# A change to a kernel

A Trainium2 kernel in raw Bass. Each change is traced through the code before it is run; then its result is given, and at the end why.

## The inputs

The reference program's inputs, by name, type and shape:

~~~text
x: float32 [32, 128, 128]
ctx_1024: float32 [32, 128, 128]
L0_attn_wq: float32 [16, 128, 8]
L0_attn_bq: float32 [16, 1, 8]
L0_attn_wk: float32 [16, 128, 8]
L0_attn_bk: float32 [16, 1, 8]
L0_attn_wv: float32 [16, 128, 8]
L0_attn_bv: float32 [16, 1, 8]
L0_attn_wo: float32 [128, 128]
L0_attn_bo: float32 [128]
L0_xattn_Wk: float32 [8, 8]
L0_xattn_Wq: float32 [8, 8]
L0_xattn_Wv: float32 [8, 8]
L0_xattn_Wo: float32 [128, 128]
L0_ffn_W1: float32 [512, 128]
L0_ffn_b1: float32 [512]
L0_ffn_W2: float32 [128, 512]
L0_ffn_b2: float32 [128]
~~~

## The kernel

This version passes the check below. Parts that the changes do not touch are left out, as marked.

~~~python
import struct
from contextlib import ExitStack
import concourse.bass as bass
from concourse import mybir
F32 = mybir.dt.float32
F16 = mybir.dt.float16
BF16 = mybir.dt.bfloat16
I16 = mybir.dt.int16
ALU = mybir.AluOpType
ACT = mybir.ActivationFunctionType
AXX = mybir.AxisListType.X
AX2 = mybir.AxisListType.XY
RMAX = bass.bass_isa.ReduceOp.max
B, S, D, H, E = 32, 128, 128, 16, 8
FF = 512
HALVES = 2
HH = H // HALVES
HQ = 4
PAIR = 2 * S
PAIRS = B // 2
SCALE = float(E) ** -0.5
EPS = 1e-5
NTERM = 3
GROUPS = 4
GROUPS_HALF = GROUPS // HALVES
GROUP_ROWS = 32
MAX_AT = GROUP_ROWS - 1
ROW_STEP = 4
MROW = 256.0
MROW_PAIR = struct.unpack("<f", struct.pack("<HH", 0x5C00, 0x5C00))[0]
Q_PARTS = (0, 0, 1)
K_PARTS = (0, 1, 0)
MAGIC = 12582912.0
NAMES = ("sq", "sk", "cq", "ck")
NHC = FF // 128
CH = 1024
NCH = B * S // CH
NU = NCH * NHC
NG = B // 4
RNG, TOP, SC, INV, ZR, ZU, ZP, LO, HI, OUT, ROUT, EOUT = range(12)
INT_TOP = 32000.0
PIECES = [(0, CH // 2), (CH // 2, CH // 2)] + [(c * CH, CH) for c in range(1, NCH)]
NP = len(PIECES)
INVERSE_AT, X_SCALES, H_SCALES = 5, 12, 17
DVE_PIECES = 3
DVE_ALONE = (1, 3, 5, 7)
MAKERS = ([u for u in range(NU) if u not in DVE_ALONE], list(DVE_ALONE))
INT_ORDER = [u for c in range(NCH) for u in sorted(range(c * NHC, (c + 1) * NHC), key=lambda u: u not in DVE_ALONE)]
LEAD_PAIRS = 6
ORDER = [("S", i) for i in range(LEAD_PAIRS)]
for _i in range(PAIRS - LEAD_PAIRS):
    ORDER += [("C", _i), ("S", LEAD_PAIRS + _i)]
ORDER += [("C", _i) for _i in range(PAIRS - LEAD_PAIRS, PAIRS)]
RING = 4
LOADS = 2
TASKS = 2 * B
FIRST_SLOT, LAST_SLOT = -5, TASKS + 3
QK_AT, V_AT, CK_AT, FILL_AT, VC_AT, BIAS_AT = 5, 4, 5, 4, 3, -1
XT_AT, XN_AT, CT_AT, CN_AT = 8, 3, 9, 6
Q_AT = 6
XT_LATER_AT, CQ_AT, X1_TURNED = 11, 8, 8
CROSS_RING_AT = (1, 3, 5, 11)
LEAD_SLOTS = 2
EXT_AT = [(4 * i, 4) for i in range(B // 4 - 1)] + [(B - 4, 2), (B - 2, 2)]
NEXT = len(EXT_AT)
EXT_SLOTS = {TASKS - 2: (0, 1), TASKS - 1: (2, 3), TASKS: (4, 5), TASKS + 1: (6,), TASKS + 2: (7,)}
class Task:
    def __init__(self, kind, m, pos):
        self.kind, self.m, self.pos = kind, m, pos
        self.pair, self.half = divmod(m, 2)
        self.ring = self.pair % RING
        self.par, self.place = pos % 2, pos % 4
    @property
    def q(self):
        return "sq" if self.kind == "S" else "cq"
    @property
    def k(self):
        return "sk" if self.kind == "S" else "ck"
SEQ = [Task(kind, 2 * i + half, 2 * at + half) for at, (kind, i) in enumerate(ORDER) for half in range(2)]
S_POS = {t.m: t.pos for t in SEQ if t.kind == "S"}
C_POS = {t.m: t.pos for t in SEQ if t.kind == "C"}
S_FIRST = {S_POS[2 * i]: i for i in range(PAIRS)}
C_FIRST = {C_POS[2 * i]: i for i in range(PAIRS)}
def task(k):
    return SEQ[k] if 0 <= k < TASKS else None
LATE_STATS = TASKS - 2
def late_stats(k):
    return task(k - 4) if k <= LATE_STATS else None
def outputs(k):
    if k <= LATE_STATS:
        places = [k - 5]
    elif k == LATE_STATS + 1:
        places = [k - 5, k - 4]
    else:
        places = [k - 4]
    return [task(p) for p in places if task(p) is not None]
def tasks_to(k):
    return min(max(k + 1, 0), TASKS)
def s_to(k):
    return sum(p <= k for p in S_POS.values())
def k_pair(k):
    return S_FIRST.get(k + QK_AT)
def q_pair(k):
    i = S_FIRST.get(k + Q_AT)
    if i is not None and i >= LEAD_PAIRS:
        return i
    i = S_FIRST.get(k + QK_AT)
    return i if i is not None and i < LEAD_PAIRS else None
def xT_pairs(k):
    ahead = [(i, XT_AT if i < LEAD_PAIRS else XT_LATER_AT) for i in range(LOADS, PAIRS)]
    return [i for i, at in ahead if S_POS[2 * i] - at == k]
def cq_pairs(k):
    free = [C_POS[2 * (i - 2)] - FILL_AT + 1 if i > 1 else FIRST_SLOT for i in range(PAIRS)]
    return [i for i in range(PAIRS) if max(C_POS[2 * i] - CQ_AT, S_POS[2 * i] + X1_TURNED, free[i]) == k]
def projections_at(k):
    found = (q_pair(k), k_pair(k), S_FIRST.get(k + V_AT), C_FIRST.get(k + CK_AT))
    return next((i for i in found if i is not None), None)
def over_slots(slot):
    for k in range(FIRST_SLOT, LAST_SLOT + 1):
        slot(k)
def decoder_layer(nc, xT, xN, cT, cN, wq, wk, wv, bq, bk, bv, woT_u, bo, Wk, Wq, Wv, woT_x,
                  w1T, b1, w2T, b2, out):
    with ExitStack() as ctx:
        def sb(name, shape, dt=F32):
            return ctx.enter_context(nc.sbuf_tensor(name, shape, dt))
        def sem(name):
            return ctx.enter_context(nc.semaphore(name))
# ... lines 128 to 141 left out
        minus_half = sb("minus_half", [128, 1])
        w1_sb, w2_sb = sb("w1_sb", [128, FF]), sb("w2_sb", [128, FF])
        w1_q, w2_q = sb("w1_q", [128, FF], BF16), sb("w2_q", [128, FF], BF16)
# ... lines 145 to 165 left out
        def v_aug(kind, ring, half):
            at = (2 * ring + half) * v_tile
            return v_words[kind][:, at:at + v_tile].rearrange("p (h c) -> p h c", h=H)
        def v_places(words_, i, first, count):
            return words_.rearrange("p (b i j c) -> p b i j c", i=2, j=4, c=32)[:, :, i, :, first:first + count]
        def v_pair(kind, ring):
            return v_words[kind][:, 2 * ring * v_tile:2 * (ring + 1) * v_tile]
# ... lines 173 to 182 left out
        x2_all = sb("x2_all", [128, B, D])
        x2_ext = sb("x2_ext", [128, 2, NEXT])
        hT = arena_h[:, :].rearrange("p (c t) -> p c t", c=NHC)
        hq = arena_q[:, :].bitcast(BF16).rearrange("p (c t) -> p c t", c=NHC)
        xqT = sb("xqT", [128, B * S], BF16)
        x_word = [sb(f"x_word{i}", [128, CH], I16) for i in range(2)]
        x_int = [sb(f"x_int{i}", [128, CH], BF16) for i in range(2)]
        ext = [sb(f"ext{i}", [128, 2]) for i in range(2)]
        top, top_diag = [sb(f"top{i}", [2, 1]) for i in range(2)], [sb(f"top_diag{i}", [2, 2]) for i in range(2)]
        qs = [sb(f"quant{i}", [128, 12]) for i in range(2)]
        h_ext = sb("h_ext", [128, 2, NU + 1])
        y_out = [sb(f"y_out{i}", [128, 4, D]) for i in range(4)]
        o_stats, o_mv = sb("o_stats", [128, 8, 6]), [sb(f"o_mv{i}", [128, 4, 2]) for i in range(4)]
        o_root, minus_col = [sb(f"o_root{i}", [128, 4, 4]) for i in range(4)], sb("minus_col", [128, 1])
        ident_out = sb("ident_out", [128, 128])
        ps = ctx.enter_context(nc.psum_tensor("ps", [128, 8 * 512], F32))
        def bank(i, n=1):
            return ps[:, 512 * i:512 * (i + n)]
        ps_s1 = bank(0, 2)
        ps_s2 = bank(2, 2)
        ps_u = bank(4)
        ps_t = bank(5)
        ps_x = bank(6)
        ps_o = ps_t[:, 2 * S:3 * S]
        ps_p = bank(7)
        ps_ext = bank(7)
        w_q, w_k, w_v, w_b = sem("wq_landed"), sem("wk_landed"), sem("wv_landed"), sem("bq_bk_landed")
        w_out, w_cross, w_ffn = sem("w_out_landed"), sem("w_cross_landed"), sem("w_ffn_landed")
# ... lines 211 to 214 left out
        s_stacks = {kind: [sem(f"stacks_{name}{i}_landed") for i in range(RING)] for kind, name in (("S", "self"), ("C", "cross"))}
# ... lines 216 to 224 left out
        w_ready, w_step, dve_step = sem("w_abs_ready"), sem("w_quant_step"), sem("dve_step")
# ... lines 226 to 236 left out
        split_done = {n: sem(f"split_{n}") for n in NAMES}
        xb, vc, mm = sem("x_bias_done"), sem("v_ctx_done"), sem("min_max_done")
        f_ext, f_et, f_top, f_all = (sem("extremes_done"), sem("extremes_turned"), sem("extremes_diagonal"),
                                     sem("extremes_shared"))
        w_magic, w_ints = sem("w_magic_done"), sem("w_ints_done")
        w_turned, w_diag, w_shared = sem("w_abs_turned"), sem("w_abs_diagonal"), sem("w_abs_shared")
        f_xm, f_xi, f_xt, f_xo = (sem("x_words_done"), sem("x_int_done"), sem("x_int_turned"), sem("xqT_done"))
        f_h, f_g, f_mx = sem("ffn1_done"), sem("gelu_done"), sem("h_extreme_done")
        f_hm, f_hd, f_hi = sem("h_words_act"), sem("h_words_dve"), sem("h_int_done")
        f_out, f_zr, f_ru = sem("out_scale_done"), sem("zero_point_done"), sem("out_root_unit_done")
        f_lh, q_step, f_xp = sem("h_bounds_done"), sem("pool_scale_step"), sem("x_int_pool_done")
        f_b, f_id, f_y = sem("x2_bias_done"), sem("ident_out_done"), sem("ffn2_done")
        f_bs, f_ag, f_ve, f_rx, f_sh = (sem("o_stats_done"), sem("o_mean_var_done"), sem("o_var_eps_done"),
                                        sem("o_root_done"), sem("o_shift_done"))
        f_za, f_zd = sem("o_normalised_act"), sem("o_normalised_dve")
        block = ctx.enter_context(nc.Block())
        def made_before(u):
            return MAKERS[u in DVE_ALONE].index(u)
        def h_words(u, first=0, count=CH):
            j = made_before(u)
            if j < 2:
                place = xqT[:, (2 * (u in DVE_ALONE) + j) * CH:][:, 0:CH].bitcast(I16)
            else:
                c, hc = divmod(MAKERS[u in DVE_ALONE][j - 2], NHC)
                place = hT[:, hc, c * CH:(c + 1) * CH].bitcast(I16)[:, 0:CH]
            return place[:, first:first + count]
        def low_words(tile):
            return tile.bitcast(mybir.dt.int16).rearrange("p (t w) -> p t w", w=2)[:, :, 0]
        def out_order(tile):
            return tile.rearrange("p (h e) -> p e h", h=H)
        def by_group(tile):
            return tile.rearrange("p (e g a) -> p g e a", g=GROUPS, a=HQ)
        def in_groups(tile):
            return tile.rearrange("p (g e a) -> p g e a", g=GROUPS, a=HQ)
        def need(eng, semaphore, count):
            if count > 0:
                eng.wait_ge(semaphore, count)
        def landed(i, ring, each=16):
            return (i // ring + 1) * each
        def stacks_landed(name, i):
            return s_stacks["S" if name[0] == "s" else "C"][i % RING], landed(i, RING, 2 * 16 * NTERM)
        def split(eng, name, full, i):
            hi, lo = parts[name][i % 2][:, 0, :], parts[name][i % 2][:, 1, :]
            if i > 1:
                eng.wait_ge(*stacks_landed(name, i - 2))
            eng.tensor_tensor(hi, full, zero_col[:, 0:1].broadcast_to([128, PAIR]), ALU.add).then_inc(split_hi[name], 1)
            eng.wait_ge(split_hi[name], i + 1)
            eng.tensor_tensor(lo, full, hi, ALU.subtract).then_inc(split_done[name], 1)
        @block.sync
        def _(sp):
            def load_xT(i):
                if i >= LOADS:
                    sp.wait_ge(pvv, i - LOADS + 1)
                sp.dma_start(xT_in[i % LOADS][:, :], xT[:, i * PAIR:(i + 1) * PAIR]).then_inc(s_xT[i % LOADS], 16)
            def load_xN(i):
                if i >= RING:
                    sp.wait_ge(xb, i - RING + 1)
                sp.dma_start(xN_in[i % RING][:, :, :],
                             xN[2 * i:2 * i + 2].rearrange("b s d -> s b d")).then_inc(s_xN[i % RING], 16)
            def load_cT(i):
                if i >= LOADS:
                    sp.wait_ge(pck, i - LOADS + 1)
                sp.dma_start(cT_in[i % LOADS][:, :], cT[:, i * PAIR:(i + 1) * PAIR]).then_inc(s_cT[i % LOADS], 16)
            def load_cN(i):
                if i >= LOADS:
                    sp.wait_ge(vc, i - LOADS + 1)
                sp.dma_start(cN_in[i % LOADS][:, :, :],
                             cN[2 * i:2 * i + 2].rearrange("b s d -> s b d")).then_inc(s_cN[i % LOADS], 16)
            def fill(name, which, i):
                sp.wait_ge(split_done[name], i + 1)
                for t, part in enumerate(which):
                    sp.dma_start(stack[name][i % RING][t::ROW_STEP, :, :],
                                 parts[name][i % 2][:, part, :]).then_inc(stacks_landed(name, i)[0], 16)
            def ring_free(pos, i):
                if i >= RING:
                    sp.wait_ge(p2, 2 * pos[2 * (i - RING) + 1] + 2)
# ... lines 313 to 318 left out
            def setup_loads():
                for dst, src in ((bv_sb, bv), (wo_self, woT_u), (bo_wide, bo.partition_broadcast(128))):
                    sp.dma_start(dst[:, :], src).then_inc(w_out, 16)
                load_xN(0)
            def ffn_loads():
                sp.dma_start(w1_sb[:, :], w1T).then_inc(w_ffn, 16)
                sp.dma_start(w2_sb[:, :].rearrange("p (c n) -> p c n", c=NHC),
                             w2T.rearrange("(c p) n -> p c n", p=128)).then_inc(w_ffn, 16)
                sp.dma_start(b1_sb[:, :], b1).then_inc(w_ffn, 16)
                sp.dma_start(b2_wide[:, :], b2.partition_broadcast(128)).then_inc(w_ffn, 16)
# ... lines 329 to 359 left out
            for g in range(NG):
                if g < NG - 1:
                    sp.wait_ge(f_za, g + 1)
                else:
                    sp.wait_ge(f_zd, 1)
                sp.dma_start(out[4 * g:4 * g + 4].rearrange("b s d -> s b d"), y_out[g % 4][:, :, :]).then_inc(s_out[g % 4], 16)
            for i in range(4):
                sp.wait_ge(s_out[i], 16 * (NG // 4))
        @block.gpsimd
        def _(pool):
# ... lines 370 to 374 left out
            pool.memset(minus_col[:, :], -1.0)
            pool.memset(magic_col[:, :], MAGIC).then_inc(columns, 1)
            pool.memset(ident[:, :], 0.0)
            pool.memset(head_mask[:, :, :], 1.0).then_inc(mask_step, 1)
# ... lines 379 to 386 left out
            def v_ones(words_):
                for i in range(2):
                    last = pool.memset(v_places(words_, i, 16 * i + E, E), 1.0)
                last.then_inc(v_ready, 1)
            rest = v_words["S"][:, 2 * v_tile:]
# ... lines 392 to 395 left out
            def blocks():
# ... lines 397 to 407 left out
                pool.tensor_tensor(bv_wide[:, :], bv_sb[:, 0:1].broadcast_to([128, 128]),
                                   zero_col[:, 0:1].broadcast_to([128, 128]), ALU.add).then_inc(blks, 1)
            def cross_ring(r):
                pool.memset(v_pair("C", r), 0.0).then_inc(v_zeroed, 1)
                pool.memset(stack_words["ck"][r], MROW_PAIR)
                pool.memset(stack_words["cq"][r], 0.0).then_inc(c_cleared, 1)
                pool.wait_ge(v_zeroed, 2 + r)
                v_ones(v_pair("C", r))
            def slot(k):
                for v in outputs(k):
                    pool.wait_ge(ag, v.pos + 1)
                    pool.tensor_tensor(var_eps[v.par][:, :], mean_var[v.place][:, 1:2], eps_col[:, :], ALU.add).then_inc(ve, 1)
                    pool.wait_ge(ve, v.pos + 1)
                    need(pool, xn, v.pos - 3)
                    pool.tensor_tensor(rstd[v.place][:, :], var_eps[v.par][:, :], minus_half[:, :], ALU.pow).then_inc(rq, 1)
                i = S_FIRST.get(k + FILL_AT)
                if i:
# ... lines 425 to 430 left out
                if i is not None:
# ... lines 432 to 436 left out
                    pool.tensor_tensor(x_bias[i % RING][:, :, :], xN_in[i % RING][:, :, :],
                                       bias_self[:, :].unsqueeze(1).broadcast_to([128, 2, D]), ALU.add).then_inc(xb, 1)
                i = C_FIRST.get(k + VC_AT)
                if i is not None:
# ... lines 441 to 465 left out
            for i in range(DVE_PIECES, NP):
# ... lines 467 to 469 left out
                pool.tensor_scalar(x_int[i % 2][:, 0:n], x_word[i % 2][:, 0:n], qs[0][:, HI:HI + 1],
                                   qs[0][:, LO:LO + 1], ALU.min, ALU.max).then_inc(f_xp, 1)
            def x2_bias(c):
                t = x2_all[:, c * 8:(c + 1) * 8, :]
                pool.tensor_tensor(t, t, b2_wide[:, :].unsqueeze(1).broadcast_to([128, 8, D]),
                                   ALU.add).then_inc(f_b, 1)
            for c in range(NCH):
                pool.wait_ge(f_xi, DVE_PIECES)
                pool.wait_ge(f_xp, NP - DVE_PIECES)
                x2_bias(c)
            def out_scale():
                c = lambda n: qs[1][:, n:n + 1]
                pool.wait_ge(dve_step, X_SCALES + 3)
                pool.tensor_scalar(c(SC), c(RNG), 1e-8, None, ALU.max).then_inc(q_step, 1)
                pool.wait_ge(q_step, 1)
                pool.tensor_tensor(c(OUT), c(SC), w_scale[:, 1:2], ALU.mult).then_inc(f_out, 1)
                pool.wait_ge(f_zr, 1)
                pool.tensor_scalar(c(ZU), c(ZR), -MAGIC, -128.0, ALU.add, ALU.add).then_inc(q_step, 1)
                pool.wait_ge(q_step, 2)
                pool.tensor_scalar(c(ZP), c(ZU), -128.0, 127.0, ALU.max, ALU.min).then_inc(q_step, 1)
                pool.wait_ge(q_step, 3)
                pool.tensor_scalar(c(LO), c(ZP), -1.0, -128.0, ALU.mult, ALU.add)
                pool.tensor_scalar(c(HI), c(ZP), -1.0, 127.0, ALU.mult, ALU.add).then_inc(f_lh, 1)
                pool.wait_ge(f_ru, 1)
                pool.tensor_tensor(ident_out[:, :], ident[:, :], c(ROUT).broadcast_to([128, 128]), ALU.mult).then_inc(f_id, 1)
                pool.tensor_tensor(c(EOUT), c(ROUT), c(ROUT), ALU.mult).then_inc(q_step, 1)
                pool.wait_ge(q_step, 4)
                pool.tensor_tensor(c(EOUT), c(EOUT), eps_col[:, :], ALU.mult).then_inc(q_step, 1)
            out_scale()
            for g in range(NG):
                r = o_root[g % 4]
                mv = o_mv[g % 4]
                if g == 0:
                    pool.wait_ge(q_step, 5)
                pool.wait_ge(f_ag, 4 * (g + 1))
                if g >= 4:
                    pool.wait_ge(f_za, g - 3)
                pool.tensor_tensor(r[:, 0, :], mv[:, :, 1], qs[1][:, EOUT:EOUT + 1].broadcast_to([128, 4]), ALU.add).then_inc(f_ve, 1)
                pool.tensor_tensor(r[:, 3, :], mv[:, :, 0], minus_col[:, 0:1].broadcast_to([128, 4]), ALU.mult)
                pool.wait_ge(f_ve, g + 1)
                pool.tensor_tensor(r[:, 1, :], r[:, 0, :], minus_half[:, 0:1].broadcast_to([128, 4]), ALU.pow).then_inc(f_rx, 1)
                pool.wait_ge(f_rx, g + 1)
                pool.tensor_tensor(r[:, 2, :], r[:, 3, :], r[:, 1, :], ALU.mult).then_inc(f_sh, 1)
        @block.scalar
        def _(act):
# ... lines 515 to 518 left out
            for j, w in enumerate((Wk, Wq, Wv)):
                act.dma_start(small_w[:, j, :], w.unsqueeze(0).broadcast_to([H, E, E])).then_inc(w_cross, 16)
            def slot(k):
                a, z, w, v, nxt = task(k), task(k - 1), task(k - 2), task(k - 6), task(k + 1)
# ... lines 523 to 580 left out
                if k == 3:
                    act.wait_ge(w_step, 3)
                    for j, w in enumerate((w1_sb, w2_sb)):
                        act.activation(w[:, :], w[:, :], ACT.Identity, bias=magic_col[:, :],
                                       scale=w_inv[:, j:j + 1]).then_inc(w_magic, 1)
                if v is not None and v.kind == "S":
                    if w is None:
                        act.wait_ge(tx, v.m + 1)
                    need(act, split_done["cq"], v.pair - RING + 1)
                    act.copy(cq_full[v.ring][:, v.half * S:v.half * S + S], ps_x[:, 2 * S:3 * S]).then_inc(txe, 1)
            over_slots(slot)
            act.preload_act_table(ACT.Gelu)
            def x_to_words(i):
                at, n = PIECES[i]
                if i >= 2:
                    act.wait_ge(f_xi, i - 1)
                act.activation(x_word[i % 2][:, 0:n], x2_all[:, :, :].rearrange("p b d -> p (b d)")[:, at:at + n],
                               ACT.Copy, scale=qs[0][:, INV:INV + 1]).then_inc(f_xm, 1)
            def xqT_out(i):
                at, n = PIECES[i]
                act.wait_ge(f_xt, i + 1)
                act.copy(xqT[:, at:at + n], bank(i % 2).bitcast(BF16)[:, 0:n]).then_inc(f_xo, 1)
            def gelu(u, tok, src):
                c, hc = divmod(u, NHC)
                act.activation(hT[:, hc, tok], src, ACT.Gelu, bias=b1_sb[:, hc:hc + 1],
                               scale=qs[0][:, OUT:OUT + 1]).then_inc(f_g, 1)
            act.wait_ge(dve_step, INVERSE_AT)
            x_to_words(0)
            x_to_words(1)
            xqT_out(0)
            xqT_out(1)
            act.wait_ge(dve_step, X_SCALES)
            for i in range(2):
                act.wait_ge(f_h, i + 1)
                gelu(0, slice(i * 512, (i + 1) * 512), bank(2 + i))
            x_to_words(2)
            for u in range(1, NU):
                c, hc = divmod(u, NHC)
                act.wait_ge(f_h, u + 2)
                gelu(u, slice(c * CH, (c + 1) * CH), bank(2 + 2 * (u % 3), 2))
                if hc == 1 and c == 0:
                    x_to_words(3)
                if hc == 0 and 1 <= c < NCH - 2:
                    x_to_words(c + 3)
                if hc == 1 and c + 1 < NCH:
                    xqT_out(c + 2)
            act.preload_act_table_set("natural_log_exp_and_others")
            act.wait_ge(dve_step, X_SCALES + INVERSE_AT)
            def h_to_words(u):
                c, hc = divmod(u, NHC)
                h = hT[:, hc, c * CH:(c + 1) * CH]
                need(act, f_hm, made_before(u) - 1)
                act.activation(h_words(u), h, ACT.Copy, scale=qs[1][:, INV:INV + 1]).then_inc(f_hm, 1)
            def o_norm(g):
                r = o_root[g % 4]
                act.wait_ge(f_sh, g + 1)
                if g >= 4:
                    act.wait_ge(s_out[g % 4], 16 * (g // 4))
                for b in range(4):
                    last = act.activation(out_order(y_out[g % 4][:, b, :]),
                                          bank(g)[:, b * D:(b + 1) * D].rearrange("p (e h) -> p e h", h=H), ACT.Identity,
                                          bias=r[:, 2, b:b + 1], scale=r[:, 1, b:b + 1])
                last.then_inc(f_za, 1)
            for u in range(NU):
                if u not in DVE_ALONE:
# ... lines 646 to 649 left out
        def _(dve):
# ... lines 651 to 659 left out
            def pair_0():
                dve.wait_ge(b_turned, 1)
                dve.tensor_copy(bqk_sb[:, :], ps_t[:, 0:2]).then_inc(b_ready, 1)
                dve.wait_ge(columns, 1)
                for i, (name, full) in enumerate((("sq", q_full), ("sk", k_full))):
                    dve.wait_ge(eqk, i + 1)
                    split(dve, name, full[:, :], 0)
                dve.memset(stack_words["sk"][1], MROW_PAIR)
                dve.memset(stack_words["sq"][1], 0.0).then_inc(cleared, 1)
                dve.wait_ge(masks, 1)
                dve.tensor_copy(ident_b[:, :], ident[:, :])
            def folded_weights():
                dve.wait_ge(pe_setup, 1)
                dve.tensor_tensor(bias_self[:, :], ps_t[:, 0:D], bo_wide[:, :], ALU.add)
                dve.tensor_copy(g_cross[:, :], ps_t[:, D:2 * D])
                dve.tensor_copy(wo_cross[:, :], ps_t[:, 2 * D:3 * D]).then_inc(folded, 1)
            def weight_extremes():
                dve.wait_ge(w_ffn, 16 * 4)
                for j, w in enumerate((w1_sb, w2_sb)):
                    dve.tensor_reduce(w_abs[:, j:j + 1], w[:, :], AXX, ALU.max, apply_absolute_value=True).then_inc(w_ready, 1)
            quantised = [0]
            def own_step(ins):
                quantised[0] += 1
                ins.then_inc(w_step, 1)
                dve.wait_ge(w_step, quantised[0])
            def weight_top():
                dve.wait_ge(w_turned, 1)
                own_step(dve.tensor_reduce(w_top[:, :], ps_t[0:2, 2 * S:3 * S], AXX, ALU.max))
                dve.tensor_scalar(w_top_diag[:, :], ident[0:2, 0:2], w_top[:, 0:1], None, ALU.mult).then_inc(w_diag, 1)
            def weight_scale():
                dve.wait_ge(w_shared, 1)
                own_step(dve.tensor_scalar(w_scale[:, :], ps_t[:, 3 * S:3 * S + 2], 1.0 / 127.0, 1e-8, ALU.mult, ALU.max))
            def weight_ints():
                for j, (w, q) in enumerate(((w1_sb, w1_q), (w2_sb, w2_q))):
                    dve.wait_ge(w_magic, j + 1)
                    dve.tensor_scalar(q[:, :], low_words(w[:, :]), -127.0, 127.0, ALU.max, ALU.min).then_inc(w_ints, 1)
            def x2_extremes(i):
                first, count = EXT_AT[i]
                rows = x2_all[:, first:first + count, :]
                dve.wait_ge(xn, C_POS[first + count - 1] + 1)
                dve.tensor_reduce(x2_ext[:, 0, i:i + 1], rows, AX2, ALU.max).then_inc(mm, 1)
                dve.tensor_reduce(x2_ext[:, 1, i:i + 1], rows, AX2, ALU.min, negate=True).then_inc(mm, 1)
            def slot(k):
                b, w, x, late = task(k + 2), task(k - 2), task(k - 3), late_stats(k)
                def statistics(t):
                    dve.wait_ge(yy, t.pos + 1)
                    dve.bn_stats(stats[t.par][:, :], y_sb[t.place][:, :]).then_inc(bs, 1)
                def mean_variance(t):
                    dve.wait_ge(bs, t.pos + 1)
                    dve.bn_aggr(mean_var[t.place][:, :], stats[t.par][:, :]).then_inc(ag, 1)
                def new_x(t):
                    dve.wait_ge(rq, t.pos + 1)
                    if t.kind == "S":
                        dst, src = in_groups(x1_all[:, t.m, :]), by_group(y_sb[t.place][:, :])
                    else:
                        dst, src = x2_all[:, t.m, :], y_sb[t.place][:, :]
                    dve.tensor_scalar(dst, src, mean_var[t.place][:, 0:1], rstd[t.place][:, :],
                                      ALU.subtract, ALU.mult).then_inc(xn, 1)
                def maximum(half):
                    if b is None:
                        return
                    dve.wait_ge(p1, 2 * b.pos + (half + 1))
                    dve.tensor_reduce(neg_max[b.par][:, HH * half:HH * half + HH],
                                      ps_s1.rearrange("p (h k) -> p h k", h=HH), AXX, ALU.max,
                                      negate=True).then_inc(mx, 1)
                if k == -5:
                    pair_0()
                maximum(0)
                if w is not None:
                    u = ps_t[:, 0:2 * S].rearrange("p (h c) -> p h c", c=16)
                    dve.wait_ge(tu, w.pos + 1)
                    dve.reciprocal(r_sum[:, :], u[:, :, E]).then_inc(rs, 1)
                if late is not None:
                    statistics(late)
                if k > LATE_STATS:
                    for t in outputs(k):
                        new_x(t)
                if w is not None:
                    dve.wait_ge(rs, w.pos + 1)
                    dve.tensor_tensor(att[:, :, :], u[:, :, 0:E], r_sum[:, :].unsqueeze(2).broadcast_to([128, H, E]),
                                      ALU.mult).then_inc(an, 1)
                if k == 1:
                    folded_weights()
                if k == 2:
# ... lines 744 to 750 left out
                if x is not None:
                    if w is None:
                        dve.wait_ge(oo, x.pos + 1)
                    if x.kind == "S":
                        if x.half == 0:
                            dve.wait_ge(xb, x.pair + 1)
                        dst, own, residual = y_sb[x.place][:, :], ps_o, x_bias[x.ring][:, x.half, :]
                    else:
                        dst, own, residual = (by_group(y_sb[x.place][:, :]), by_group(ps_o),
                                              in_groups(x1_all[:, x.m, :]))
                    dve.tensor_tensor(dst, own, residual, ALU.add).then_inc(yy, 1)
                if k <= LATE_STATS:
                    for t in outputs(k):
                        new_x(t)
                if late is not None:
                    mean_variance(late)
                if k >= LATE_STATS and x is not None:
                    statistics(x)
                    mean_variance(x)
                if k == 4:
                    weight_ints()
                for i in EXT_SLOTS.get(k, ()):
                    x2_extremes(i)
            over_slots(slot)
            step = [0]
            def own(ins):
                step[0] += 1
                ins.then_inc(dve_step, 1)
                dve.wait_ge(dve_step, step[0])
            def shared_extremes(i):
                dve.wait_ge(f_et, i + 1)
                own(dve.tensor_reduce(top[i][:, :], ps_ext[0:2, 0:128], AXX, ALU.max))
                dve.tensor_scalar(top_diag[i][:, :], ident[0:2, 0:2], top[i][:, 0:1], None, ALU.mult).then_inc(f_top, 1)
                dve.wait_ge(f_all, i + 1)
            def scales(i):
                q, e = qs[i], ps_ext[:, 128:130]
                c = lambda n: q[:, n:n + 1]
                step[0] += 1
                dve.tensor_scalar(c(RNG), e[:, 0:1], e[:, 1:2], 1.0 / 255.0, ALU.add, ALU.mult).then_inc(dve_step, 1)
                own(dve.tensor_scalar(c(TOP), e[:, 0:1], e[:, 1:2], 1.0 / INT_TOP, ALU.max, ALU.mult))
                own(dve.scalar_tensor_tensor(out=c(TOP), in0=c(RNG), scalar=1e-8, in1=c(TOP), op0=ALU.max, op1=ALU.max))
                own(dve.reciprocal(c(INV), c(TOP)))
                if i == 1:
                    dve.tensor_scalar(c(ZR), e[:, 1:2], c(INV), MAGIC, ALU.mult, ALU.add).then_inc(f_zr, 1)
                    dve.wait_ge(f_out, 1)
                    dve.reciprocal(c(ROUT), c(OUT)).then_inc(f_ru, 1)
                    return
                own(dve.tensor_scalar(c(SC), c(RNG), 1e-8, None, ALU.max))
                own(dve.tensor_scalar(c(ZR), e[:, 1:2], c(INV), MAGIC, ALU.mult, ALU.add))
                own(dve.tensor_scalar(c(ZU), c(ZR), -MAGIC, -128.0, ALU.add, ALU.add))
                own(dve.tensor_scalar(c(ZP), c(ZU), -128.0, 127.0, ALU.max, ALU.min))
                own(dve.tensor_scalar(c(LO), c(ZP), -1.0, -128.0, ALU.mult, ALU.add))
                own(dve.tensor_scalar(c(HI), c(ZP), -1.0, 127.0, ALU.mult, ALU.add))
                own(dve.tensor_tensor(c(OUT), c(SC), w_scale[:, i:i + 1], ALU.mult))
            x2_extremes(NEXT - 1)
            dve.wait_ge(mm, 2 * NEXT)
            dve.tensor_reduce(ext[0][:, :], x2_ext[:, :, :], AXX, ALU.max).then_inc(f_ext, 1)
            shared_extremes(0)
            scales(0)
            assert step[0] == X_SCALES
            def x_ints(i):
                n = PIECES[i][1]
                dve.wait_ge(f_xm, i + 1)
                if i >= 2:
                    dve.wait_ge(f_xt, i - 1)
                dve.tensor_scalar(x_int[i % 2][:, 0:n], x_word[i % 2][:, 0:n], qs[0][:, LO:LO + 1],
                                  qs[0][:, HI:HI + 1], ALU.max, ALU.min).then_inc(f_xi, 1)
            def h_extremes(col, h):
                dve.wait_ge(f_g, col + 1)
                dve.tensor_reduce(h_ext[:, 0, col:col + 1], h, AXX, ALU.max).then_inc(f_mx, 1)
                dve.tensor_reduce(h_ext[:, 1, col:col + 1], h, AXX, ALU.min, negate=True).then_inc(f_mx, 1)
            x_ints(0)
            x_ints(1)
            for i in range(2):
                h_extremes(i, hT[:, 0, i * 512:(i + 1) * 512])
            x_ints(2)
            for u in range(1, NU):
                c, hc = divmod(u, NHC)
                h_extremes(u + 1, hT[:, hc, c * CH:(c + 1) * CH])
            dve.wait_ge(f_mx, 2 * (NU + 1))
            dve.tensor_reduce(ext[1][:, :], h_ext[:, :, :], AXX, ALU.max).then_inc(f_ext, 1)
            shared_extremes(1)
            scales(1)
            def own_words(u):
                c, hc = divmod(u, NHC)
                need(dve, f_hd, made_before(u) - 1)
                dve.tensor_scalar(h_words(u), hT[:, hc, c * CH:(c + 1) * CH], qs[1][:, INV:INV + 1], None, ALU.mult).then_inc(f_hd, 1)
            def h_ints(u, first=0, count=CH):
                c, hc = divmod(u, NHC)
                tok = slice(c * CH + first, c * CH + first + count)
                if u in DVE_ALONE:
                    dve.wait_ge(f_hd, DVE_ALONE.index(u) + 1)
                else:
                    dve.wait_ge(f_hm, made_before(u) + 1)
                dve.tensor_scalar(hq[:, hc, tok], h_words(u, first, count), qs[1][:, LO:LO + 1], qs[1][:, HI:HI + 1],
                                  ALU.max, ALU.min).then_inc(f_hi, 1)
            def o_sums(g):
                dve.wait_ge(f_y, g + 1)
                if g >= 2:
                    dve.wait_ge(f_ag, 4 * (g - 1))
                for b in range(4):
                    dve.bn_stats(o_stats[:, 4 * (g % 2) + b, :], bank(g)[:, b * D:(b + 1) * D]).then_inc(f_bs, 1)
                if g >= 4:
                    dve.wait_ge(f_sh, g - 3)
                for b in range(4):
                    dve.wait_ge(f_bs, 4 * g + b + 1)
                    dve.bn_aggr(o_mv[g % 4][:, b, :], o_stats[:, 4 * (g % 2) + b, :]).then_inc(f_ag, 1)
            for c in range(NCH - 1):
                units = INT_ORDER[c * NHC:(c + 1) * NHC]
# ... lines 860 to 862 left out
                if c == 0:
                    dve.wait_ge(f_lh, 1)
                for u in units:
                    h_ints(u)
                if c >= 1:
                    o_sums(2 * c - 2)
                    o_sums(2 * c - 1)
            assert step[0] == H_SCALES
            for half in range(2):
                for u in INT_ORDER[(NCH - 1) * NHC:]:
                    h_ints(u, half * (CH // 2), CH // 2)
                if half == 0:
                    o_sums(NG - 4)
                    o_sums(NG - 3)
            o_sums(NG - 2)
            o_sums(NG - 1)
            g = NG - 1
            dve.wait_ge(f_rx, NG)
            dve.wait_ge(s_out[g % 4], 16 * (g // 4))
            for b in range(4):
                last = dve.tensor_scalar(out_order(y_out[g % 4][:, b, :]),
                                         bank(g)[:, b * D:(b + 1) * D].rearrange("p (e h) -> p e h", h=H),
                                         o_mv[g % 4][:, b, 0:1], o_root[g % 4][:, 1, b:b + 1], ALU.subtract, ALU.mult)
            last.then_inc(f_zd, 1)
        @block.tensor
        def _(pe):
            def turn_bqk():
                pe.wait_ge(columns, 1)
                pe.wait_ge(w_b, 32)
                for j in range(2):
                    last = pe.matmul(ps_t[:, j:j + 1], bqk_row[0:1, j, :], one_cell[0:1, 0:1], start=True, stop=True,
                                     skip_group_check=True)
                last.then_inc(b_turned, 1)
            def setup_products():
                pe.wait_ge(blks, 1)
                pe.wait_ge(b_ready, 1)
                pe.matmul(ps_t[:, 0:D], bv_wide[:, :], wo_self[:, :], start=True, stop=True, skip_group_check=True)
                pe.matmul(ps_t[:, D:2 * D], blk_k[:, :], blk_q[:, :].rearrange("p (g a e) -> p g e a", g=GROUPS, a=HQ),
                          start=True, stop=True, skip_group_check=True)
                pe.matmul(ps_t[:, 2 * D:3 * D], blk_v[:, :], wo_raw[:, :], start=True, stop=True,
                          skip_group_check=True).then_inc(pe_setup, 1)
            def slot(k):
                b, a, z, w, x, v, nxt = (task(k + 2), task(k), task(k - 1), task(k - 2), task(k - 3), task(k - 6),
                                         task(k + 1))
                def operands(t):
                    tok = slice(t.half * S, t.half * S + S)
                    return stack[t.q][t.ring][:, :, tok], stack[t.k][t.ring][:, :, tok]
# ... lines 910 to 956 left out
                def projections(k):
# ... lines 958 to 976 left out
                    if kk is not None:
# ... lines 978 to 980 left out
                        pe.matmul(ps_p[:, PAIR:2 * PAIR], wk_g[:, :], xT_in[kk % LOADS][:, :], start=True, stop=True,
                                  skip_group_check=True).then_inc(pqk, 2 if q == kk else 1)
                    if vv is not None:
                        if vv == 0:
# ... lines 985 to 989 left out
                    if ck is not None:
# ... lines 991 to 993 left out
                        pe.matmul(ps_p[:, 0:PAIR], g_cross[:, :], cT_in[ck % LOADS][:, :], start=True, stop=True,
                                  skip_group_check=True).then_inc(pck, 1)
                def last_read_of_turns():
                    if task(k - 7) is not None and task(k - 7).kind == "S":
                        pe.wait_ge(txe, s_to(k - 7))
                    else:
                        need(pe, tae, tasks_to(k - 3))
# ... lines 1001 to 1015 left out
                if x is not None:
# ... lines 1017 to 1019 left out
                    pe.matmul(ps_o, attT[:, :], (wo_self if x.kind == "S" else wo_cross)[:, :],
                              start=True, stop=True, skip_group_check=True).then_inc(oo, 1)
                if w is not None:
                    if z is None:
# ... lines 1024 to 1037 left out
                if w is not None:
# ... lines 1039 to 1043 left out
                    if w.pos == 0:
                        pe.wait_ge(w_diag, 1)
                        pe.matmul(ps_t[:, 3 * S:3 * S + 2], ones_2[:, :], w_top_diag[:, :], start=True, stop=True,
                                  skip_group_check=True).then_inc(w_shared, 1)
                if v is not None and v.kind == "S":
                    pe.wait_ge(xn, v.pos + 1)
# ... lines 1050 to 1053 left out
            def turn_x(i):
                if i < DVE_PIECES:
                    pe.wait_ge(f_xi, i + 1)
                else:
                    pe.wait_ge(f_xp, i - DVE_PIECES + 1)
                if i >= 2:
                    pe.wait_ge(f_xo, i - 1)
                for b in range(PIECES[i][1] // S):
                    last = pe.transpose(bank(i % 2).bitcast(BF16)[:, b * S:(b + 1) * S],
                                        x_int[i % 2][:, b * S:(b + 1) * S], ident_b[:, :])
                last.then_inc(f_xt, 1)
            def share_extremes(i):
                pe.wait_ge(f_ext, i + 1)
                pe.transpose(ps_ext[0:2, 0:128], ext[i][:, :], ident[:, :]).then_inc(f_et, 1)
                pe.wait_ge(f_top, i + 1)
                pe.matmul(ps_ext[:, 128:130], ones_2[:, :], top_diag[i][:, :], start=True, stop=True,
                          skip_group_check=True).then_inc(f_all, 1)
            share_extremes(0)
            pe.wait_ge(w_ints, 2)
            turn_x(0)
            turn_x(1)
            for u in range(NU):
                c, hc = divmod(u, NHC)
                if u >= 3:
                    pe.wait_ge(f_g, u - 1)
                for i in range(2):
                    pe.wait_ge(f_xo, i + 1 if u == 0 else c + 2)
                    last = pe.matmul(bank(2 + 2 * (u % 3) + i), w1_q[:, hc * 128:(hc + 1) * 128],
                                     xqT[:, c * CH + i * 512:c * CH + (i + 1) * 512], start=True, stop=True)
                    if u == 0 or i == 1:
                        last.then_inc(f_h, 1)
                if hc == 1 and c < NCH - 1:
                    turn_x(c + 2)
            pe.wait_ge(f_g, NU + 1)
            share_extremes(1)
            def residual(g):
                pe.wait_ge(f_b, g // 2 + 1)
                pe.matmul(bank(g), ident_out[:, :], x2_all[:, 4 * g:4 * g + 4, :].rearrange("p b d -> p (b d)"),
                          start=True, stop=False, skip_group_check=True)
            pe.wait_ge(f_id, 1)
            pe.wait_ge(f_g, NU + 1)
            residual(0)
            residual(1)
            for g in range(NG):
                c = g // 2
                pe.wait_ge(f_hi, (c + 1) * NHC if g < NG - 1 else NU + NHC)
                for b in range(4):
                    for hc in range(NHC):
                        tok = (4 * g + b) * S
                        last = pe.matmul(bank(g)[:, b * D:(b + 1) * D], hq[:, hc, tok:tok + S],
                                         w2_q[:, hc * D:(hc + 1) * D], start=False, stop=(hc == NHC - 1),
                                         skip_group_check=True)
                last.then_inc(f_y, 1)
                if g + 2 < NG:
                    residual(g + 2)
def kernel(**inputs):
# ... lines 1110 to 1116 left out
    def by_e(v):
        return v.reshape(*v.shape[:-1], H, E).swapaxes(-1, -2).reshape(v.shape)
# ... lines 1119 to 1142 left out
    args = [nc.dram_tensor(n, v.shape, _mybir.dt.from_np(v.dtype), kind="ExternalInput").ap()
            for n, v in arrays.items()]
    out = nc.dram_tensor("out_dram", (B, S, D), _mybir.dt.float32, kind="ExternalOutput").ap()
# ... lines 1146 to 1149 left out
~~~

## The check

Each version is built for the chip and then run in the instruction-level simulator with its race detector on. The run must end, and the outputs must be finite and agree with the reference within bounds. A version can fail by a data race, a semaphore race, a deadlock, NaN or inf, wrong values, a read of memory that it has not written, or a refusal by the build. The simulator fills memory that was never written with NaN and refuses most reads of bytes that still belong to an earlier tile.

## Change 1, to the kernel above

~~~diff
--- before.py
+++ after.py
@@ -37,12 +37,12 @@
 NCH = B * S // CH
 NU = NCH * NHC
 NG = B // 4
-RNG, TOP, SC, INV, ZR, ZU, ZP, LO, HI, OUT, ROUT, EOUT = range(12)
+RNG, TOP, SC, INV, ZR, ZU, LO, HI, OUT, ROUT, EOUT = range(11)
 INT_TOP = 32000.0
 PIECES = [(0, CH // 2), (CH // 2, CH // 2)] + [(c * CH, CH) for c in range(1, NCH)]
 NP = len(PIECES)
-INVERSE_AT, X_SCALES, H_SCALES = 5, 12, 17
-DVE_PIECES = 3
+INVERSE_AT, X_SCALES, H_SCALES = 5, 11, 16
+DVE_PIECES = 2
 DVE_ALONE = (1, 3, 5, 7)
 MAKERS = ([u for u in range(NU) if u not in DVE_ALONE], list(DVE_ALONE))
 INT_ORDER = [u for c in range(NCH) for u in sorted(range(c * NHC, (c + 1) * NHC), key=lambda u: u not in DVE_ALONE)]
@@ -84,6 +84,7 @@
 def task(k):
     return SEQ[k] if 0 <= k < TASKS else None
 LATE_STATS = TASKS - 2
+SUM_AHEAD = TASKS + 2
 def late_stats(k):
     return task(k - 4) if k <= LATE_STATS else None
 def outputs(k):
@@ -189,7 +190,7 @@
         x_int = [sb(f"x_int{i}", [128, CH], BF16) for i in range(2)]
         ext = [sb(f"ext{i}", [128, 2]) for i in range(2)]
         top, top_diag = [sb(f"top{i}", [2, 1]) for i in range(2)], [sb(f"top_diag{i}", [2, 2]) for i in range(2)]
-        qs = [sb(f"quant{i}", [128, 12]) for i in range(2)]
+        qs = [sb(f"quant{i}", [128, 11]) for i in range(2)]
         h_ext = sb("h_ext", [128, 2, NU + 1])
         y_out = [sb(f"y_out{i}", [128, 4, D]) for i in range(4)]
         o_stats, o_mv = sb("o_stats", [128, 8, 6]), [sb(f"o_mv{i}", [128, 4, 2]) for i in range(4)]
@@ -484,12 +485,11 @@
                 pool.wait_ge(q_step, 1)
                 pool.tensor_tensor(c(OUT), c(SC), w_scale[:, 1:2], ALU.mult).then_inc(f_out, 1)
                 pool.wait_ge(f_zr, 1)
-                pool.tensor_scalar(c(ZU), c(ZR), -MAGIC, -128.0, ALU.add, ALU.add).then_inc(q_step, 1)
+                pool.tensor_scalar(c(ZU), c(ZR), -1.0, MAGIC, ALU.mult, ALU.add).then_inc(q_step, 1)
                 pool.wait_ge(q_step, 2)
-                pool.tensor_scalar(c(ZP), c(ZU), -128.0, 127.0, ALU.max, ALU.min).then_inc(q_step, 1)
+                pool.tensor_scalar(c(LO), c(ZU), 0.0, -255.0, ALU.min, ALU.max).then_inc(q_step, 1)
                 pool.wait_ge(q_step, 3)
-                pool.tensor_scalar(c(LO), c(ZP), -1.0, -128.0, ALU.mult, ALU.add)
-                pool.tensor_scalar(c(HI), c(ZP), -1.0, 127.0, ALU.mult, ALU.add).then_inc(f_lh, 1)
+                pool.tensor_scalar(c(HI), c(LO), 1.0, 255.0, ALU.mult, ALU.add).then_inc(f_lh, 1)
                 pool.wait_ge(f_ru, 1)
                 pool.tensor_tensor(ident_out[:, :], ident[:, :], c(ROUT).broadcast_to([128, 128]), ALU.mult).then_inc(f_id, 1)
                 pool.tensor_tensor(c(EOUT), c(ROUT), c(ROUT), ALU.mult).then_inc(q_step, 1)
@@ -501,6 +501,12 @@
                 mv = o_mv[g % 4]
                 if g == 0:
                     pool.wait_ge(q_step, 5)
+                if g == NG - 1:
+                    pool.wait_ge(f_ve, g + 1)
+                    for b in (0, 2):
+                        pool.tensor_tensor(r[:, 1, b:b + 2], r[:, 0, b:b + 2], minus_half[:, 0:1].broadcast_to([128, 2]),
+                                           ALU.pow).then_inc(f_rx, 1)
+                    break
                 pool.wait_ge(f_ag, 4 * (g + 1))
                 if g >= 4:
                     pool.wait_ge(f_za, g - 3)
@@ -592,7 +598,9 @@
             act.preload_act_table(ACT.Gelu)
             def x_to_words(i):
                 at, n = PIECES[i]
-                if i >= 2:
+                if i - 2 >= DVE_PIECES:
+                    act.wait_ge(f_xp, i - 1 - DVE_PIECES)
+                elif i >= 2:
                     act.wait_ge(f_xi, i - 1)
                 act.activation(x_word[i % 2][:, 0:n], x2_all[:, :, :].rearrange("p b d -> p (b d)")[:, at:at + n],
                                ACT.Copy, scale=qs[0][:, INV:INV + 1]).then_inc(f_xm, 1)
@@ -618,12 +626,10 @@
                 c, hc = divmod(u, NHC)
                 act.wait_ge(f_h, u + 2)
                 gelu(u, slice(c * CH, (c + 1) * CH), bank(2 + 2 * (u % 3), 2))
-                if hc == 1 and c == 0:
-                    x_to_words(3)
-                if hc == 0 and 1 <= c < NCH - 2:
+                if hc == 2 and c + 1 < NCH:
+                    xqT_out(c + 2)
+                if hc == 2 and c + 2 < NCH:
                     x_to_words(c + 3)
-                if hc == 1 and c + 1 < NCH:
-                    xqT_out(c + 2)
             act.preload_act_table_set("natural_log_exp_and_others")
             act.wait_ge(dve_step, X_SCALES + INVERSE_AT)
             def h_to_words(u):
@@ -731,7 +737,7 @@
                     dve.reciprocal(r_sum[:, :], u[:, :, E]).then_inc(rs, 1)
                 if late is not None:
                     statistics(late)
-                if k > LATE_STATS:
+                if LATE_STATS < k != SUM_AHEAD:
                     for t in outputs(k):
                         new_x(t)
                 if w is not None:
@@ -767,6 +773,9 @@
                 if k >= LATE_STATS and x is not None:
                     statistics(x)
                     mean_variance(x)
+                if k == SUM_AHEAD:
+                    for t in outputs(k):
+                        new_x(t)
                 if k == 4:
                     weight_ints()
                 for i in EXT_SLOTS.get(k, ()):
@@ -795,13 +804,14 @@
                     dve.wait_ge(f_out, 1)
                     dve.reciprocal(c(ROUT), c(OUT)).then_inc(f_ru, 1)
                     return
+                step[0] += 1
+                dve.tensor_scalar(c(ZR), e[:, 1:2], c(INV), MAGIC, ALU.mult, ALU.add).then_inc(dve_step, 1)
                 own(dve.tensor_scalar(c(SC), c(RNG), 1e-8, None, ALU.max))
-                own(dve.tensor_scalar(c(ZR), e[:, 1:2], c(INV), MAGIC, ALU.mult, ALU.add))
-                own(dve.tensor_scalar(c(ZU), c(ZR), -MAGIC, -128.0, ALU.add, ALU.add))
-                own(dve.tensor_scalar(c(ZP), c(ZU), -128.0, 127.0, ALU.max, ALU.min))
-                own(dve.tensor_scalar(c(LO), c(ZP), -1.0, -128.0, ALU.mult, ALU.add))
-                own(dve.tensor_scalar(c(HI), c(ZP), -1.0, 127.0, ALU.mult, ALU.add))
+                step[0] += 1
+                dve.tensor_scalar(c(ZU), c(ZR), -1.0, MAGIC, ALU.mult, ALU.add).then_inc(dve_step, 1)
                 own(dve.tensor_tensor(c(OUT), c(SC), w_scale[:, i:i + 1], ALU.mult))
+                own(dve.tensor_scalar(c(LO), c(ZU), 0.0, -255.0, ALU.min, ALU.max))
+                own(dve.tensor_scalar(c(HI), c(LO), 255.0, None, ALU.add))
             x2_extremes(NEXT - 1)
             dve.wait_ge(mm, 2 * NEXT)
             dve.tensor_reduce(ext[0][:, :], x2_ext[:, :, :], AXX, ALU.max).then_inc(f_ext, 1)
@@ -877,9 +887,14 @@
             o_sums(NG - 2)
             o_sums(NG - 1)
             g = NG - 1
-            dve.wait_ge(f_rx, NG)
+            dve.wait_ge(f_ag, 4 * NG)
+            dve.wait_ge(f_za, g - 3)
+            dve.tensor_scalar(o_root[g % 4][:, 0, :], o_mv[g % 4][:, :, 1], qs[1][:, EOUT:EOUT + 1], None,
+                              ALU.add).then_inc(f_ve, 1)
             dve.wait_ge(s_out[g % 4], 16 * (g // 4))
             for b in range(4):
+                if b % 2 == 0:
+                    dve.wait_ge(f_rx, NG + b // 2)
                 last = dve.tensor_scalar(out_order(y_out[g % 4][:, b, :]),
                                          bank(g)[:, b * D:(b + 1) * D].rearrange("p (e h) -> p e h", h=H),
                                          o_mv[g % 4][:, b, 0:1], o_root[g % 4][:, 1, b:b + 1], ALU.subtract, ALU.mult)
@@ -1082,16 +1097,22 @@
                                      xqT[:, c * CH + i * 512:c * CH + (i + 1) * 512], start=True, stop=True)
                     if u == 0 or i == 1:
                         last.then_inc(f_h, 1)
-                if hc == 1 and c < NCH - 1:
+                if hc == 2 and c < NCH - 1:
                     turn_x(c + 2)
+            def unread_products(count):
+                for _ in range(count):
+                    pe.matmul(bank(0), w1_q[:, 0:128], xqT[:, 0:512], start=True, stop=True)
             pe.wait_ge(f_g, NU + 1)
+            pe.wait_ge(f_xo, NP)
+            pe.wait_ge(f_mx, 2 * (NU + 1) - 6)
+            unread_products(10)
             share_extremes(1)
+            unread_products(8)
             def residual(g):
                 pe.wait_ge(f_b, g // 2 + 1)
                 pe.matmul(bank(g), ident_out[:, :], x2_all[:, 4 * g:4 * g + 4, :].rearrange("p b d -> p (b d)"),
                           start=True, stop=False, skip_group_check=True)
             pe.wait_ge(f_id, 1)
-            pe.wait_ge(f_g, NU + 1)
             residual(0)
             residual(1)
             for g in range(NG):
~~~

### Trace

1. The diff in order.
   - The `ZP` column is dropped, `X_SCALES` and `H_SCALES` become 11 and 16, and `DVE_PIECES` goes from 3 to 2.
   - `SUM_AHEAD` = 66 is added, and `qs` tiles become 11 wide.
   - Pool `out_scale` uses a new `ZU`, `LO`, `HI` form.
   - Pool's group 7 reduces to a wait on `f_ve` and two `pow` ops incrementing `f_rx`.
   - ACT `x_to_words` waits on `f_xp` or `f_xi`; `x_to_words` and `xqT_out` move to `hc == 2`.
   - DVE `new_x` moves within slot 66, and `scales` is shortened.
   - The DVE tail makes `o_root[3][:, 0, :]` and increments `f_ve`.
   - PE moves `turn_x` to `hc == 2`, adds `unread_products` into bank 0 reading `xqT[:, 0:512]`, and drops a repeated `f_g` wait.

2. Do the zero-point formulas agree? With n = `ZR` - MAGIC, the old `LO` was -clamp(n-128, -128, 127) - 128 = -clamp(n, 0, 255), and `HI` was `LO` + 255. The new `ZU` is -n, `LO` is max(min(-n, 0), -255), and `HI` is `LO` + 255. The values are equal, and `range(11)` fits 11 columns.

3. Do the DVE counts fit? In `scales(0)` the top is 1, `RNG` 2, `TOP` 3 and 4, `INV` 5, `ZR` 6, `SC` 7 (waited), `ZU` 8, `OUT` 9 (waited), `LO` 10 and `HI` 11. That matches `INVERSE_AT` and `X_SCALES`. `ZU` reads `ZR` after the wait for 7, and `LO` reads `ZU` after the wait for 9. The second pass gives top 12, `RNG` 13, `TOP` 14 and 15, `INV` 16, so `H_SCALES` holds. Pool waits for 14, past `RNG`. Pool's `q_step` still runs 1 to 5, and `HI` reads `LO` after the wait for 3. Both asserts hold.

4. Does the slot 66 move break anything? `outputs(66)` gives task 62. Its `ag` of 63 comes from DVE slot 65, so Pool can raise `rq` to 63 without slot 66's later DVE work. `statistics(task(63))` reads `y_sb` place 3 and `new_x` reads place 2. `EXT_SLOTS[66]` is piece 7, batches 28 and 29, at `C_POS` 61 at most, with `xn` already at 62. This closes.

5. Does the ACT/PE reordering deadlock? NP = 5.
   - PE runs units 0, 1, 2, then `turn_x(2)` (`f_xp` 1, `f_xo` 1). Unit 4 waits `f_xo` 3.
   - ACT runs `x_to_words(2)` before gelu 1; after gelu 2 it runs `xqT_out(2)` and `x_to_words(3)`.
   - Middle trip: `turn_x(3)` follows unit 6, and after gelu 6 ACT runs `xqT_out(3)` and `x_to_words(4)`.
   - Last: `turn_x(4)` follows unit 10, `xqT_out(4)` follows gelu 10, and unit 12 waits `f_xo` 5.
   Each producer is queued ahead of its waiter, so no cycle shows.

6. Who makes piece 2 now? Pool's loop is `for i in range(DVE_PIECES, NP)`, now 2, 3, 4. It writes `x_int[0][:, 0:1024]` for i = 2 and increments `f_xp`. PE's `turn_x(2)` takes the `f_xp` branch because 2 < 2 is false, and waits `f_xp` 1. On DVE the line `x_ints(2)` after the first two `h_extremes` is not in the diff and is unconditional. DVE therefore also writes `x_int[0][:, 0:1024]`, after `f_xm` 3 and `f_xt` 1.

7. Is there an order between these two writers? DVE's waits name no Pool semaphore. Pool's own waits for the loop are in left-out lines 467 to 469, so an order of Pool's write after DVE's cannot be read there. Separately, DVE's `x_ints(2)` follows `h_extremes(1)`, which waits only for `f_g` 2. PE's `turn_x(2)` waits on Pool's `f_xp`, not on DVE's third `f_xi`, so no printed line orders DVE's write with the transposes' read of `x_int[0]`.

8. Does the reader side show the same? `x_to_words(4)` rewrites `x_word[0]`. Its wait is now `f_xp` 4-1-2 = 1, where it used to be `f_xi` 3. DVE's `x_ints(2)` reads `x_word[0]`, and ACT never waits for that read. The gelus do not wait on `h_extremes` either. This is a second conflict from the same leftover call. Both engines compute identical values, so the numbers need not suffer, but the accesses are unordered.

9. Are the unread products safe? Bank 0 is free: `f_xo` 5 covers ACT's last read of the turned pieces, and `residual(0)` follows on PE in program order with `start=True`. `share_extremes(1)` uses bank 7, last read by gelu 14, covered by `f_g` 17. The source is `xqT[:, 0:512]`. `h_words(0)` has `made_before(0)` = 0 and place `xqT[:, 0:CH]`, which ACT writes in `h_to_words(0)`.

10. Does a line hold ACT back from the second batch of eight? ACT waits `dve_step` 16. That comes from DVE after `f_all` 2, which is raised inside `share_extremes(1)`, before `unread_products(8)`. The eight products increment nothing. Their reads of `xqT[:, 0:512]` and ACT's write of the same bytes are unordered by the printed lines (646 to 649 are left out, but no printed PE semaphore is raised after these products before `f_y`, which itself needs the integer words). The first ten products precede `f_all` in PE order and close.

11. Is the shared `f_ve` sound? Pool raises it for groups 0 to 6, DVE for group 7. DVE waits `f_ag` 32 and `f_za` 4, and `o_sums(7)` waits `f_sh` 4. Pool's groups 4 to 6 are not ordered before DVE's increment, so Pool's wait `f_ve` 7 can be met by six of its own plus DVE's. This is a possible semaphore race, late in the run. DVE's `EOUT` read is covered: `f_sh` 4 lies past Pool's `q_step` 5. For `f_rx`, Pool alone reaches 8 and 9, and DVE's waits match.

12. Weighing. The earliest fault is the leftover `x_ints(2)`, which conflicts on `x_int[0]` and `x_word[0]` during the first feed-forward units. Next is the PE read of `xqT` against ACT's words, and last the shared `f_ve`. The first two are data races that no printed wait closes. The kernel would otherwise finish with right values, so the forecast is that the race detector reports a data race.

Verdict before the run: it fails with a data race (chance of passing: 4 in 100).

### Result

The version failed with a data race.

~~~text
RaceCondition: Single-core race (core 0)
WRITE(x_int0) without proper synchronization with prior op WRITE(x_int0) which is Pool instruction #350, but this WRITE is only synchronized with Pool instructions through #349.
Prior Instruction I-1281 :  PL TensorScalarPtr wait:S[x_int_turned]>=1 out=[dt.bfloat16@x_int0_set:[[1024, 128], [1, 1024]]] in=[dt.int16@x_word0_set:[[1024, 128], [1, 1024]], dt.float32@quant0_set+7:[[11, 128], [1, 1]], dt.float32@quant0_set+6:[[11, 128], [1, 1]]] op0=AluOpType.min reverse0=False op1=AluOpType.max reverse1=False apply_transpose=False is_tensor_scalar_addr=False is_scalar_tensor_tensor=False is_tensor_tensor_scan=False negate_second_output=False  update:S[x_int_pool_done]++1
Current Instruction I-3652 : DVE TensorScalarPtr wait:S[x_int_turned]>=1 out=[dt.bfloat16@x_int0_set:[[1024, 128], [1, 1024]]] in=[dt.int16@x_word0_set:[[1024, 128], [1, 1024]], dt.float32@quant0_set+6:[[11, 128], [1, 1]], dt.float32@quant0_set+7:[[11, 128], [1, 1]]] op0=AluOpType.max reverse0=False op1=AluOpType.min reverse1=False apply_transpose=False is_tensor_scalar_addr=False is_scalar_tensor_tensor=False is_tensor_tensor_scan=False negate_second_output=False  update:S[x_int_done]++1
~~~

## Trying a fix

Step 6 found it: the leftover `x_ints(2)` is DVE's I-3652, and piece 2 in Pool's loop is #350 (I-1281), both writing `x_int0` after `x_int_turned` 1. The repair is to leave Pool as sole writer. The hazards of steps 10 and 11 are mended too.

~~~diff
--- before.py
+++ after.py
@@ -834,5 +834,4 @@
             for i in range(2):
                 h_extremes(i, hT[:, 0, i * 512:(i + 1) * 512])
-            x_ints(2)
             for u in range(1, NU):
                 c, hc = divmod(u, NHC)
@@ -890,4 +889,5 @@
             dve.wait_ge(f_ag, 4 * NG)
             dve.wait_ge(f_za, g - 3)
+            dve.wait_ge(f_rx, NG - 1)
             dve.tensor_scalar(o_root[g % 4][:, 0, :], o_mv[g % 4][:, :, 1], qs[1][:, EOUT:EOUT + 1], None,
                               ALU.add).then_inc(f_ve, 1)
@@ -1102,5 +1102,5 @@
             def unread_products(count):
                 for _ in range(count):
-                    pe.matmul(bank(0), w1_q[:, 0:128], xqT[:, 0:512], start=True, stop=True)
+                    pe.matmul(bank(0), w1_q[:, 0:128], w1_q[:, 0:512], start=True, stop=True)
             pe.wait_ge(f_g, NU + 1)
             pe.wait_ge(f_xo, NP)
~~~

`f_xi` now ends at 2, the most any printed wait asks. The unread products read `w1_q`, complete at `w_ints` 2 and not rewritten by printed lines. `f_rx` 7 puts DVE's `f_ve` increment after Pool's wait for 7; Pool reaches it from `f_ag` 28, already raised, so no cycle appears. The risk is a left-out line, such as Pool's waits before piece 2, or another hidden fault; passing looks likely. Chance of passing: 86 in 100.

The patched version passed the check.

The run confirms that the three edits together pass; the patched version was not run on a chip. Removing `x_ints(2)` cures the reported race and leaves Pool as piece 2's only maker. No run tested alone the `w1_q` source or the wait for `f_rx` 7. The first keeps all eighteen unread products; the second adds an order: DVE's last variance now waits for Pool's group 6 `pow`.

## Why change 1 failed

The message and the code give the rule: two engines writing the same bytes need a semaphore between them. Before, `DVE_PIECES = 3` gave piece 2 to DVE alone.

The Trainium skill's architecture overview calls unsynchronized access by parallel engines a real hazard. Overlapping writes of piece 2 alone would store equal integers; a late DVE write could strike `x_int[0]` once it holds piece 4. Whether a chip's timing reaches that is not run.

The trace in hindsight. The forecast was right. Step 6 decided it by noticing that `x_ints(2)` stayed while Pool's range began at 2, and step 7 found no order between the writers.

Step 7 left Pool's waits open because those lines are left out. The message shows Pool waiting for `x_int_turned` at 1, which puts its write after DVE's piece 0 and in no order with DVE's piece 2. It also names Pool's write as the prior one, so no left-out wait held that write back for DVE's.

The failing run stopped before settling steps 8, 10 and 11. In the patched version the late read of `x_word[0]` of step 8 is gone with `x_ints(2)`. The products of step 10 read `w1_q` instead of `xqT`, and the wait for `f_rx` 7 puts DVE's `f_ve` increment of step 11 after Pool's wait for 7. No run shows whether either hazard alone would have been reported.

Step 8's "Both engines compute identical values" holds only while `x_word[0]` still holds piece 2. The same step shows that ACT may write piece 4 there before DVE has read it, and then DVE can store other integers. Step 12's "would otherwise finish with right values" is a guess, not run.

To carry over. When a constant that divides pieces of work between two engines changes, list every call on both sides, including unrolled ones with literal indices, and check that each piece has exactly one maker and that the waits on its buffers, directly or through a chain of other waits, follow that maker's increment.
